# A change to a kernel

A Trainium2 kernel in Tile for eight cores. Each change is traced through the code before it is run; then its result is given, and at the end why.

## The inputs

From the reference program:

~~~python
kernel_name = 'mk_perceiver_d1_seqx_r2_65d08a'
~~~

The reference program's inputs, by name, type and shape, before any split over the cores:

~~~text
x: bfloat16 [16, 64, 512]
ctx_1024: bfloat16 [16, 1601, 512]
L0_xattn_Wq: bfloat16 [512, 512]
L0_xattn_bq: bfloat16 [512]
L0_xattn_Wk: bfloat16 [512, 512]
L0_xattn_bk: bfloat16 [512]
L0_xattn_Wv: bfloat16 [512, 512]
L0_xattn_bv: bfloat16 [512]
L0_attn_Wq: bfloat16 [64, 512]
L0_attn_Wk: bfloat16 [64, 512]
L0_attn_Wphi: bfloat16 [64]
L0_attn_Wy_w: bfloat16 [512, 512]
L0_attn_Wy_b: bfloat16 [512]
L0_attn_We_w: bfloat16 [512, 64]
L0_attn_We_b: bfloat16 [512]
L0_ffn_gate_weight: bfloat16 [8, 512]
L0_ffn_e_score_correction_bias: bfloat16 [8]
L0_ffn_gate_proj: bfloat16 [8, 256, 512]
L0_ffn_up_proj: bfloat16 [8, 256, 512]
L0_ffn_down_proj: bfloat16 [8, 512, 256]
~~~

## The kernel

This version passes the check below.

~~~python
import concourse.bass as bass
import concourse.tile as tile
from concourse import mybir
from concourse.kernels.custom_comms.mesh import tile_mesh_allgather_device
from concourse.masks import make_identity
F32 = mybir.dt.float32
BF = mybir.dt.bfloat16
HF = mybir.dt.float16
ACT = mybir.ActivationFunctionType
ALU = mybir.AluOpType
AX = mybir.AxisListType
CORES = ("core_a", "core_b", "hbm")
T = 1601
NC_FULL = 12
TAIL = T - NC_FULL * 128
def input_shard_spec():
    return {
        "x": (CORES, None, None),
        "ctx_1024": (CORES, None, None),
        "L0_ffn_gate_proj": (CORES, None, None),
        "L0_ffn_up_proj": (CORES, None, None),
        "L0_ffn_down_proj": (CORES, None, None),
    }
def kernel(tc, ins, outs):
    nc = tc.nc
    out = outs[0]
    RG = [list(range(8))]
    with tc.sbuf_pool(name="sb", bufs=1) as sb:
        def st(shape, dt, name):
            return sb.tile(shape, dt, name=name)
        s1_cm = tc.sbuf_pool(name="s1", bufs=1)
        s1 = s1_cm.__enter__()
        def st1(shape, dt, name):
            return s1.tile(shape, dt, name=name)
        ident = st([128, 128], BF, "ident")
        identf = st([128, 128], F32, "identf")
        make_identity(nc, ident[:])
        make_identity(nc, identf[:])
        identh = st([128, 128], HF, "identh")
        nc.vector.tensor_copy(out=identh[:], in_=ident[:])
        epsr = st([128, 1], F32, "epsr")
        nc.vector.memset(epsr[:], 1e-8)
        neps = st([128, 1], F32, "neps")
        nc.vector.memset(neps[:], -1e-4)
        mhalf = st([128, 1], F32, "mhalf")
        nc.vector.memset(mhalf[:], -0.5)
        lneps = st([128, 1], F32, "lneps")
        nc.vector.memset(lneps[:], 1e-5)
        ones = st([128, 128], BF, "ones")
        nc.vector.memset(ones[:], 1.0)
        wsrc = st([128, 512], BF, "wsrc")
        nc.vector.memset(wsrc[:], 0.0)
        bqp = st([128, 512], BF, "bqp")
        nc.vector.memset(bqp[:], 0.0)
        bvp = st([128, 512], BF, "bvp")
        nc.vector.memset(bvp[:], 0.0)
        bya = st([128, 512], BF, "bya")
        nc.vector.memset(bya[:], 0.0)
        wph2 = st([128, 2], BF, "wph2")
        nc.vector.memset(wph2[:], 0.0)
        x_sb = st([128, 512], BF, "x_sb")
        nc.sync.dma_start(out=x_sb[:], in_=ins["x"].rearrange("b s d -> (b s) d"))
        nc.scalar.dma_start(out=bqp[0:1, :], in_=ins["L0_xattn_bq"][None, :])
        wg = st([128, 2, 512], BF, "wg")
        nc.sync.dma_start(out=wg[:], in_=ins["L0_ffn_gate_proj"][0].rearrange("(c p) d -> p c d", p=128))
        wu = st([128, 2, 512], BF, "wu")
        nc.sync.dma_start(out=wu[:], in_=ins["L0_ffn_up_proj"][0].rearrange("(c p) d -> p c d", p=128))
        wd = st([128, 4, 256], BF, "wd")
        nc.sync.dma_start(out=wd[:], in_=ins["L0_ffn_down_proj"][0].rearrange("(c p) d -> p c d", p=128))
        wq = st1([128, 4, 512], BF, "wq")
        nc.sync.dma_start(out=wq[:], in_=ins["L0_xattn_Wq"].rearrange("(c p) d -> p c d", p=128))
        wk = st1([128, 4, 512], BF, "wk")
        nc.sync.dma_start(out=wk[:], in_=ins["L0_xattn_Wk"].rearrange("(c p) d -> p c d", p=128))
        ctx = [st1([128, 13, 512], BF, f"ctx{b}") for b in range(2)]
        cin = ins["ctx_1024"]
        def load_ctx(g):
            for b in range(2):
                nc.sync.dma_start(
                    out=ctx[b][:, 4 * g : 4 * g + 4, :],
                    in_=cin[b, 0:1536, :].rearrange("(p c) d -> p c d", c=12)[:, 4 * g : 4 * g + 4, :],
                )
        load_ctx(0)
        load_ctx(1)
        load_ctx(2)
        for b in range(2):
            nc.sync.dma_start(out=ctx[b][0:TAIL, 12, :], in_=cin[b, 1536:T, :])
        gw = st([8, 512], BF, "gw")
        ebias = st([128, 8], BF, "ebias")
        nc.sync.dma_start(out=bvp[0:1, :], in_=ins["L0_xattn_bv"][None, :])
        nc.sync.dma_start(out=bya[0:1, :], in_=ins["L0_attn_Wy_b"][None, :])
        nc.sync.dma_start(out=bya[1:2, :], in_=ins["L0_attn_We_b"][None, :])
        for b in range(2):
            nc.sync.dma_start(out=wph2[64 * b : 64 * b + 64, b : b + 1], in_=ins["L0_attn_Wphi"][:, None])
        nc.sync.dma_start(out=gw[:], in_=ins["L0_ffn_gate_weight"][:, :])
        nc.sync.dma_start(out=ebias[:], in_=ins["L0_ffn_e_score_correction_bias"][None, :].broadcast_to([128, 8]))
        wv = st1([128, 4, 512], BF, "wv")
        nc.sync.dma_start(out=wv[:], in_=ins["L0_xattn_Wv"].rearrange("(c p) d -> p c d", p=128))
        wa = st([128, 512], BF, "wa")
        nc.sync.dma_start(out=wa[0:64, :], in_=ins["L0_attn_Wq"][:, :])
        nc.sync.dma_start(out=wa[64:128, :], in_=ins["L0_attn_Wk"][:, :])
        wy = st([128, 4, 512], BF, "wy")
        nc.sync.dma_start(out=wy[:], in_=ins["L0_attn_Wy_w"].rearrange("(c p) d -> p c d", p=128))
        we = st([128, 4, 64], BF, "we")
        nc.sync.dma_start(out=we[:], in_=ins["L0_attn_We_w"].rearrange("(c p) d -> p c d", p=128))
        def act_copy(out, in_):
            nc.scalar.activation(out=out, in_=in_, func=ACT.Copy)
        dve_copy = nc.vector.tensor_copy
        ENG = mybir.EngineType
        def split(src, hi, lo):
            act_copy(hi, src)
            nc.vector.tensor_tensor(out=lo, in0=src, in1=hi, op=ALU.subtract)
        def k4(ap):
            return ap.rearrange("p (k t) -> p k t", k=4)
        ps_cm = tc.psum_pool(name="ps", bufs=2)
        ps = ps_cm.__enter__()
        def tr_tile(dt=BF):
            return ps.tile([128, 1024], dt, name="tr", tag="tr", bufs=3)
        def mm_tile():
            return ps.tile([128, 512], F32, name="mm", tag="mm", bufs=2)
        def warm(p, n):
            for _ in range(n):
                nc.tensor.matmul(p[:], lhsT=wsrc[:, 0:128], rhs=wsrc[:], start=True, stop=True)
        def warm_mm(n):
            warm(mm_tile(), n)
        def warm_tr(n):
            if n:
                warm(ps.tile([128, 512], F32, name="trw", tag="tr", bufs=3), n)
        def tr_half(w, wT, kk, cp):
            p = tr_tile()
            for k in range(2):
                for c in range(4):
                    o = k * 512 + c * 128
                    nc.tensor.transpose(p[:, o : o + 128], w[:, c, 128 * (2 * kk + k) : 128 * (2 * kk + k) + 128], ident[:])
            cp(out=wT[:, 2 * kk : 2 * kk + 2, :], in_=p[:].rearrange("p (k e) -> p k e", k=2))
        sched_cm = tc.manual_schedule(engines={ENG.PE, ENG.Activation, ENG.DVE})
        sched_cm.__enter__()
        wps = mm_tile()
        warm(wps, 8)
        xn = st1([128, 512], F32, "xn")
        st1_ = st([128, 6], F32, "st1_")
        mv1 = st([128, 2], F32, "mv1")
        rs1 = st([128, 1], F32, "rs1")
        nc.vector.bn_stats(out=st1_[:], in_=x_sb[:])
        nc.vector.bn_aggr(out=mv1[:], in_=st1_[:])
        nc.vector.tensor_scalar(out=rs1[:], in0=mv1[:, 1:2], scalar1=1e-5, scalar2=None, op0=ALU.add)
        nc.gpsimd.tensor_tensor(out=rs1[:], in0=rs1[:], in1=mhalf[:], op=ALU.pow)
        sel = st([128, 64, 64], HF, "sel")
        nc.gpsimd.tensor_copy(out=sel[0:64], in_=identh[0:64, 0:64].unsqueeze(2).broadcast_to([64, 64, 64]))
        nc.gpsimd.tensor_copy(out=sel[64:128], in_=identh[64:128, 64:128].unsqueeze(1).broadcast_to([64, 64, 64]))
        wT = st([128, 3072], BF, "wT")
        wAll = st([128, 8, 3072], BF, "wAll")
        def expert_tr(w, o0, nk, nc_, cp):
            p = tr_tile()
            for k in range(nk):
                for c in range(nc_):
                    o = (k * nc_ + c) * 128
                    nc.tensor.transpose(p[:, o : o + 128], w[:, c, 128 * k : 128 * k + 128], ident[:])
            cp(out=wT[:, o0 : o0 + 1024], in_=p[:])
        expert_tr(wg, 0, 4, 2, act_copy)
        expert_tr(wu, 1024, 4, 2, act_copy)
        wqT = st1([128, 4, 512], BF, "wqT")
        tr_half(wq, wqT, 0, act_copy)
        nc.vector.tensor_scalar(out=xn[:], in0=x_sb[:], scalar1=mv1[:, 0:1], scalar2=rs1[:], op0=ALU.subtract, op1=ALU.mult)
        xnTh = st([128, 4, 128], HF, "xnTh")
        xnTl = st([128, 4, 128], HF, "xnTl")
        p = mm_tile()
        for k in range(4):
            nc.tensor.transpose(p[:, 128 * k : 128 * k + 128], xn[:, 128 * k : 128 * k + 128], identf[:])
        tr_half(wq, wqT, 1, dve_copy)
        split(k4(p[:]), xnTh[:], xnTl[:])
        warm_tr(1)
        qTh = st([128, 4, 128], BF, "qTh")
        qTl = st([128, 4, 128], BF, "qTl")
        p = mm_tile()
        for e in range(4):
            o = p[:, 128 * e : 128 * e + 128]
            for n, s in enumerate((xnTh, xnTl)):
                for k in range(4):
                    nc.tensor.matmul(o, lhsT=wqT[:, k, 128 * e : 128 * e + 128], rhs=s[:, k, :], start=(n == 0 and k == 0), stop=False)
            nc.tensor.matmul(o, lhsT=bqp[:, 128 * e : 128 * e + 128], rhs=ones[:], start=False, stop=True)
        split(k4(p[:]), qTh[:], qTl[:])
        ctxT = [st1([128, 4, T], BF, f"ctxT{b}") for b in range(2)]
        def ctx_tr(b, c, cp):
            p = tr_tile()
            for k in range(4):
                for ci in range(2):
                    o = k * 256 + ci * 128
                    nc.tensor.transpose(p[:, o : o + 128], ctx[b][:, c + ci, 128 * k : 128 * k + 128], ident[:])
            cp(out=ctxT[b][:, :, 128 * c : 128 * c + 256], in_=k4(p[:]))
        def tail_tr(b, cp):
            p = tr_tile()
            for k in range(4):
                nc.tensor.transpose(p[:, 128 * k : 128 * k + TAIL], ctx[b][0:TAIL, 12, 128 * k : 128 * k + 128], ident[0:TAIL, 0:TAIL])
            cp(out=ctxT[b][:, :, 1536:T], in_=k4(p[:, 0:512])[:, :, 0:TAIL])
        P = st1([128, T], HF, "P")
        PT = st1([128, 13, 128], HF, "PT")
        nmt = st([128, 4], F32, "nmt")
        nm1 = st([128, 1], F32, "nm1")
        nm2 = st([128, 1], F32, "nm2")
        nm = st([128, 1], F32, "nm")
        corr = st([128, 1], F32, "corr")
        tot = st([128, 2], F32, "tot")
        sums = st([128, 4], F32, "sums")
        rsum = st([128, 1], F32, "rsum")
        crs = st([128, 1], F32, "crs")
        a1 = st1([128, 512], F32, "a1")
        att = st1([128, 512], HF, "att")
        attTh = st1([128, 4, 128], HF, "attTh")
        wvT = st1([128, 4, 512], BF, "wvT")
        x1 = st([128, 512], F32, "x1")
        waT = st([128, 4, 128], BF, "waT")
        wyT = st([128, 4, 512], BF, "wyT")
        weT = st([128, 512], BF, "weT")
        gwT = st([128, 4, 8], BF, "gwT")
        gwTf = st([128, 4, 8], F32, "gwTf")
        psS_cm = tc.psum_pool(name="psS", bufs=1)
        psS = psS_cm.__enter__()
        def s_tile():
            return psS.tile([128, 512], F32, name="S", tag="S", bufs=3)
        qkh = st([128, 4, 128], BF, "qkh")
        qkl = st([128, 4, 128], BF, "qkl")
        def width(n):
            return 512 if n < 3 else TAIL
        def scores(n):
            S = s_tile()
            w = width(n)
            for m, s in enumerate((qkh, qkl)):
                for k in range(4):
                    for b in range(2):
                        nc.tensor.matmul(
                            S[64 * b : 64 * b + 64, 0:w],
                            lhsT=s[:, k, 64 * b : 64 * b + 64],
                            rhs=ctxT[b][:, k, 512 * n : 512 * n + w],
                            start=(m == 0 and k == 0), stop=(m == 1 and k == 3),
                        )
            return S
        def maxes(S, n):
            nc.vector.tensor_reduce(out=nmt[:, n : n + 1], in_=S[:, 0 : width(n)], axis=AX.X, op=ALU.max, negate=True)
        def exps(S, n, bias):
            nc.scalar.activation(out=P[:, 512 * n : 512 * n + width(n)], in_=S[:, 0 : width(n)], func=ACT.Exp, bias=bias, accum_out=sums[:, n : n + 1])
        def pts(n, cp):
            p = tr_tile(HF)
            if n < 3:
                for c in range(4):
                    nc.tensor.transpose(p[:, 128 * c : 128 * c + 128], P[:, 512 * n + 128 * c : 512 * n + 128 * c + 128], identh[:])
                cp(out=PT[:, 4 * n : 4 * n + 4, :], in_=k4(p[:, 0:512]))
            else:
                nc.tensor.transpose(p[0:TAIL, 0:128], P[:, 1536:T], identh[:])
                cp(out=PT[0:TAIL, 12, :], in_=p[0:TAIL, 0:128])
        def avs(av, c0, c1, first, last):
            for c in range(c0, c1):
                w = 128 if c < 12 else TAIL
                for b in range(2):
                    nc.tensor.matmul(av[64 * b : 64 * b + 64, :], lhsT=PT[0:w, c, 64 * b : 64 * b + 64], rhs=ctx[b][0:w, c, :], start=(first and c == c0), stop=(last and c == c1 - 1))
        ctx_tr(0, 0, act_copy)
        ctx_tr(0, 2, dve_copy)
        p = mm_tile()
        for d in range(4):
            o = p[:, 128 * d : 128 * d + 128]
            for n, s in enumerate((qTh, qTl)):
                for e in range(4):
                    nc.tensor.matmul(o, lhsT=wk[:, e, 128 * d : 128 * d + 128], rhs=s[:, e, :], start=(n == 0 and e == 0), stop=(n == 1 and e == 3))
        split(k4(p[:]), qkh[:], qkl[:])
        ctx_tr(1, 0, act_copy)
        ctx_tr(1, 2, dve_copy)
        ctx_tr(0, 4, act_copy)
        S0 = scores(0)
        ctx_tr(0, 6, dve_copy)
        ctx_tr(1, 4, act_copy)
        ctx_tr(1, 6, dve_copy)
        maxes(S0, 0)
        S1 = scores(1)
        maxes(S1, 1)
        nc.vector.tensor_tensor(out=nm1[:], in0=nmt[:, 0:1], in1=nmt[:, 1:2], op=ALU.min)
        expert_tr(wd, 2048, 2, 4, act_copy)
        tile_mesh_allgather_device(tc, wAll[:], wT[:], "R p f -> S p R f", replica_groups=RG)
        exps(S0, 0, nm1[:])
        ctx_tr(0, 8, dve_copy)
        ctx_tr(1, 8, dve_copy)
        exps(S1, 1, nm1[:])
        ctx_tr(0, 10, dve_copy)
        ctx_tr(1, 10, act_copy)
        pts(0, dve_copy)
        pts(1, dve_copy)
        S2 = scores(2)
        tail_tr(0, act_copy)
        tail_tr(1, act_copy)
        tr_half(wv, wvT, 0, act_copy)
        maxes(S2, 2)
        S3 = scores(3)
        av1 = mm_tile()
        avs(av1, 0, 8, True, True)
        maxes(S3, 3)
        nc.vector.tensor_tensor(out=nm2[:], in0=nm1[:], in1=nmt[:, 2:3], op=ALU.min)
        nc.vector.tensor_tensor(out=nm[:], in0=nm2[:], in1=nmt[:, 3:4], op=ALU.min)
        exps(S2, 2, nm[:])
        exps(S3, 3, nm[:])
        nc.scalar.activation(out=corr[:], in_=nm1[:], func=ACT.Exp, scale=-1.0, bias=nm[:])
        nc.vector.tensor_reduce(out=tot[:], in_=sums[:].rearrange("p (h n) -> p h n", h=2), axis=AX.X, op=ALU.add)
        nc.vector.scalar_tensor_tensor(out=rsum[:], in0=tot[:, 0:1], scalar=corr[:], in1=tot[:, 1:2], op0=ALU.mult, op1=ALU.add)
        nc.vector.reciprocal(out=rsum[:], in_=rsum[:])
        nc.vector.tensor_tensor(out=crs[:], in0=rsum[:], in1=corr[:], op=ALU.mult)
        pts(2, dve_copy)
        pts(3, dve_copy)
        nc.scalar.activation(out=a1[:], in_=av1[:], func=ACT.Copy, scale=crs[:])
        p = tr_tile()
        for k in range(4):
            nc.tensor.transpose(p[:, 128 * k : 128 * k + 128], wa[:, 128 * k : 128 * k + 128], ident[:])
        act_copy(waT[:], k4(p[:, 0:512]))
        av2 = mm_tile()
        avs(av2, 8, 13, True, True)
        tr_half(wv, wvT, 1, act_copy)
        p = tr_tile()
        for k in range(4):
            nc.tensor.transpose(p[:, 8 * k : 8 * k + 8], gw[:, 128 * k : 128 * k + 128], ident[0:8, 0:8])
        act_copy(gwTf[:], p[:, 0:32].rearrange("p (k t) -> p k t", k=4))
        x1p = s_tile()
        for h in range(2):
            cs_ = slice(256 * h, 256 * h + 256)
            nc.tensor.matmul(x1p[:, cs_], lhsT=ident[:], rhs=x_sb[:, cs_], start=(h == 0), stop=False)
            nc.tensor.matmul(x1p[:, cs_], lhsT=ones[:], rhs=bvp[:, cs_], start=False, stop=False)
        p2 = tr_tile(HF)
        pwy = tr_tile()
        def wy_tr(p, kk):
            for k in range(2):
                for c in range(4):
                    o = k * 512 + c * 128
                    nc.tensor.transpose(p[:, o : o + 128], wy[:, c, 128 * (2 * kk + k) : 128 * (2 * kk + k) + 128], ident[:])
        def wy_copy(p, kk, cp):
            cp(out=wyT[:, 2 * kk : 2 * kk + 2, :], in_=p[:].rearrange("p (k e) -> p k e", k=2))
        wy_tr(pwy, 0)
        for h in range(2):
            cs_ = slice(256 * h, 256 * h + 256)
            nc.vector.scalar_tensor_tensor(out=att[:, cs_], in0=av2[:, cs_], scalar=rsum[:], in1=a1[:, cs_], op0=ALU.mult, op1=ALU.add)
            for k in (2 * h, 2 * h + 1):
                nc.tensor.transpose(p2[:, 128 * k : 128 * k + 128], att[:, 128 * k : 128 * k + 128], identh[:])
        for h in range(2):
            cs_ = slice(256 * h, 256 * h + 256)
            dve_copy(out=attTh[:, 2 * h : 2 * h + 2, :], in_=p2[:, cs_].rearrange("p (k t) -> p k t", k=2))
        dum = st([128, 1], F32, "dum")
        nc.scalar.activation(out=dum[:], in_=epsr[:], func=ACT.Sqrt)
        wy_copy(pwy, 0, act_copy)
        st2 = st([128, 2, 6], F32, "st2")
        mv2 = st([128, 2], F32, "mv2")
        rs2 = st([128, 1], F32, "rs2")
        for k in range(4):
            for h in range(2):
                cs_ = slice(256 * h, 256 * h + 256)
                nc.tensor.matmul(x1p[:, cs_], lhsT=attTh[:, k, :], rhs=wvT[:, k, cs_], start=False, stop=(k == 3 and h == 1))
        for h in range(2):
            nc.vector.bn_stats(out=st2[:, h, :], in_=x1p[:, 256 * h : 256 * h + 256])
        nc.vector.bn_aggr(out=mv2[:], in_=st2[:])
        nc.scalar.activation(out=rs2[:], in_=mv2[:, 1:2], func=ACT.Sqrt, bias=lneps[:])
        nc.vector.reciprocal(out=rs2[:], in_=rs2[:])
        n2 = st([128, 512], HF, "n2")
        n2Th = st([128, 4, 128], HF, "n2Th")
        pwy = tr_tile()
        wy_tr(pwy, 1)
        pwe = tr_tile()
        for b in range(2):
            for c in range(4):
                nc.tensor.transpose(pwe[64 * b : 64 * b + 64, 128 * c : 128 * c + 128], we[:, c, :], ident[:])
        warm_mm(3)
        p2 = tr_tile(HF)
        for h in range(2):
            cs_ = slice(256 * h, 256 * h + 256)
            nc.vector.tensor_scalar(out=n2[:, cs_], in0=x1p[:, cs_], scalar1=mv2[:, 0:1], scalar2=rs2[:], op0=ALU.subtract, op1=ALU.mult)
            for k in (2 * h, 2 * h + 1):
                nc.tensor.transpose(p2[:, 128 * k : 128 * k + 128], n2[:, 128 * k : 128 * k + 128], identh[:])
        act_copy(x1[:], x1p[:])
        for h in range(2):
            cs_ = slice(256 * h, 256 * h + 256)
            dve_copy(out=n2Th[:, 2 * h : 2 * h + 2, :], in_=p2[:, cs_].rearrange("p (k t) -> p k t", k=2))
        act_copy(weT[:], pwe[:, 0:512])
        psS_cm.__exit__(None, None, None)
        s1_cm.__exit__(None, None, None)
        s2_cm = tc.sbuf_pool(name="s2", bufs=1, reuse_waits="tile")
        s2_ = s2_cm.__enter__()
        def s2p(shape, dt, name):
            return s2_.tile(shape, dt, name=name)
        ps2_cm = tc.psum_pool(name="ps2", bufs=1, reuse_waits="tile")
        ps2 = ps2_cm.__enter__()
        def z_tile():
            return ps2.tile([128, 512], F32, name="zp", tag="zp", bufs=2)
        qkp = mm_tile()
        for k in range(4):
            for b in range(2):
                for w in range(2):
                    nc.tensor.matmul(
                        qkp[64 * w : 64 * w + 64, 64 * b : 64 * b + 64],
                        lhsT=n2Th[:, k, 64 * b : 64 * b + 64], rhs=waT[:, k, 64 * w : 64 * w + 64],
                        start=(k == 0 and b == 0), stop=(k == 3 and b == 1))
        qk2h = st([128, 128], HF, "qk2h")
        nc.vector.tensor_copy(out=qk2h[:], in_=qkp[:, 0:128])
        Z = s2p([128, 64, 64], HF, "Z")
        E = s2p([128, 64, 64], HF, "E")
        ET = s2p([128, 32, 128], HF, "ET")
        R = st([128, 32, 2, 2], HF, "R")
        sT = st([128, 64], F32, "sT")
        nmx = st([64, 2], F32, "nmx")
        ex = st([64, 128], F32, "ex")
        den = st([64, 2], F32, "den")
        pn = st([64, 128], HF, "pn")
        vy = [st([128, 512], HF, f"vy{b}") for b in range(2)]
        Ewh = st([128, 2, 64], HF, "Ewh")
        for t in (R, Ewh):
            nc.gpsimd.memset(t[:], 0.0)
        x2 = st([128, 512], F32, "x2")
        sps = ps2.tile([128, 64], F32, name="sps")
        selv = sel[:].rearrange("p i j -> p (i j)")
        Zv = Z[:].rearrange("p i j -> p (i j)")
        Ev = E[:].rearrange("p i j -> p (i j)")
        def z(ch):
            zp = z_tile()
            for b in range(2):
                nc.tensor.matmul(zp[64 * b : 64 * b + 64, :], lhsT=qk2h[:, 64 * b : 64 * b + 64], rhs=selv[:, 512 * ch : 512 * ch + 512], start=True, stop=True)
            nc.vector.tensor_scalar(out=Zv[:, 512 * ch : 512 * ch + 512], in0=zp[:], scalar1=0.0, scalar2=None, op0=ALU.max)
        def sq(c0, c1):
            nc.scalar.activation(out=Ev[:, 512 * c0 : 512 * c1], in_=Zv[:, 512 * c0 : 512 * c1], func=ACT.Sqrt, bias=epsr[:])
        def s_mms(ch):
            for ip in range(4 * ch, 4 * ch + 4):
                nc.tensor.matmul(sps[:, 2 * ip : 2 * ip + 2], lhsT=Ev[:, 128 * ip : 128 * ip + 128], rhs=wph2[:], start=True, stop=True)
        def e_trs(p, ch):
            for ip in range(4 * ch, 4 * ch + 4):
                o = 128 * (ip % 8)
                nc.tensor.transpose(p[:, o : o + 128], Ev[:, 128 * ip : 128 * ip + 128], identh[:])
        def et_copy(p, pr, cp):
            cp(out=ET[:, 8 * pr : 8 * pr + 8, :], in_=p[:].rearrange("p (i t) -> p i t", i=8))
        def vy_mms(b):
            p = mm_tile()
            for d in range(2):
                nc.tensor.matmul(p[64 * d : 64 * d + 64, :], lhsT=ones[:, 0:64], rhs=bya[:], start=True, stop=False)
            for k in range(4):
                for d in range(2):
                    nc.tensor.matmul(p[64 * d : 64 * d + 64, :], lhsT=n2Th[:, k, 64 * b : 64 * b + 64], rhs=wyT[:, k, :], start=False, stop=(k == 3))
            return p
        z(0)
        sq(0, 1)
        z(1)
        sq(1, 2)
        wy_copy(pwy, 1, act_copy)
        z(2)
        z(3)
        sq(2, 4)
        s_mms(0)
        s_mms(1)
        e0 = tr_tile(HF)
        e_trs(e0, 0)
        e_trs(e0, 1)
        z(4)
        z(5)
        sq(4, 6)
        et_copy(e0, 0, dve_copy)
        s_mms(2)
        s_mms(3)
        z(6)
        e1 = tr_tile(HF)
        e_trs(e1, 2)
        e_trs(e1, 3)
        z(7)
        sq(6, 7)
        sq(7, 8)
        vp0 = vy_mms(0)
        s_mms(4)
        s_mms(5)
        e2 = tr_tile(HF)
        e_trs(e2, 4)
        e_trs(e2, 5)
        et_copy(e1, 1, dve_copy)
        s_mms(6)
        s_mms(7)
        dve_copy(out=sT[:], in_=sps[:])
        nc.scalar.activation(out=dum[:], in_=epsr[:], func=ACT.Exp)
        e3 = tr_tile(HF)
        e_trs(e3, 6)
        e_trs(e3, 7)
        p = z_tile()
        nc.tensor.transpose(p[0:64, 0:128], sT[:], identf[:])
        nc.vector.tensor_reduce(out=nmx[:], in_=p[0:64, 0:128].rearrange("p (h j) -> p h j", h=2), axis=AX.X, op=ALU.max, negate=True)
        for h in range(2):
            nc.scalar.activation(out=ex[:, 64 * h : 64 * h + 64], in_=p[0:64, 64 * h : 64 * h + 64], func=ACT.Exp, bias=nmx[:, h : h + 1], accum_out=den[:, h : h + 1])
        x2p = z_tile()
        nc.tensor.matmul(x2p[:], lhsT=identf[:], rhs=x1[:], start=True, stop=False)
        et_copy(e2, 2, dve_copy)
        nc.vector.tensor_scalar(out=den[:], in0=den[:], scalar1=1e-9, scalar2=None, op0=ALU.add)
        nc.vector.reciprocal(out=den[:], in_=den[:])
        nc.vector.tensor_tensor(
            out=pn[:].rearrange("p (h j) -> p h j", h=2), in0=ex[:].rearrange("p (h j) -> p h j", h=2),
            in1=den[:].unsqueeze(2).broadcast_to([64, 2, 64]), op=ALU.mult)
        act_copy(vy[0][:], vp0[:])
        et_copy(e3, 3, act_copy)
        p = tr_tile(HF)
        nc.tensor.transpose(p[:, 0:64], pn[:], identh[0:64, 0:64])
        pv = p[:, 0:64].rearrange("p (i b) -> p i b", b=2)
        dve_copy(out=R[0:64, :, 0, :], in_=pv[0:64])
        dve_copy(out=R[64:128, :, 1, :], in_=pv[64:128])
        vp1 = vy_mms(1)
        ewp = ps.tile([128, 64, 2], F32, name="ewp", tag="mm", bufs=2)
        for ip in range(32):
            nc.tensor.matmul(
                ewp[:, 2 * ip : 2 * ip + 2, :], lhsT=ET[:, ip, :],
                rhs=R[:, ip, :, :].rearrange("p h b -> p (h b)"), start=True, stop=True)
        nc.vector.tensor_scalar(out=Ewh[0:64, 0, :], in0=ewp[0:64, :, 0], scalar1=-1e-4, scalar2=None, op0=ALU.add)
        nc.scalar.activation(out=Ewh[64:128, 1, :], in_=ewp[64:128, :, 1], func=ACT.Identity, bias=neps[64:128, :])
        act_copy(vy[1][:], vp1[:])
        for b in range(2):
            nc.tensor.matmul(x2p[64 * b : 64 * b + 64, :], lhsT=R[:].rearrange("p i h b -> p (i h) b")[:, :, b], rhs=vy[b][:], start=False, stop=False)
        for h in range(2):
            for b in range(2):
                cs_ = slice(256 * h, 256 * h + 256)
                nc.tensor.matmul(x2p[64 * b : 64 * b + 64, cs_], lhsT=Ewh[:, b, :], rhs=weT[:, cs_], start=False, stop=(h == 1))
        st3 = st([128, 2, 6], F32, "st3")
        mv3 = st([128, 2], F32, "mv3")
        rs3 = st([128, 1], F32, "rs3")
        for h in range(2):
            nc.vector.bn_stats(out=st3[:, h, :], in_=x2p[:, 256 * h : 256 * h + 256])
        nc.vector.bn_aggr(out=mv3[:], in_=st3[:])
        nc.vector.tensor_scalar(out=rs3[:], in0=mv3[:, 1:2], scalar1=1e-5, scalar2=None, op0=ALU.add)
        nc.gpsimd.tensor_tensor(out=rs3[:], in0=rs3[:], in1=mhalf[:], op=ALU.pow)
        act_copy(x2[:], x2p[:])
        warm_tr(5)
        n3 = s2p([128, 512], F32, "n3")
        n3Th = s2p([128, 4, 128], HF, "n3Th")
        n3T = s2p([128, 4, 128], F32, "n3T")
        pn3 = [mm_tile(), ps.tile([128, 512], F32, name="trn", tag="tr", bufs=3)]
        for h in range(2):
            cs_ = slice(256 * h, 256 * h + 256)
            nc.vector.tensor_scalar(out=n3[:, cs_], in0=x2p[:, cs_], scalar1=mv3[:, 0:1], scalar2=rs3[:], op0=ALU.subtract, op1=ALU.mult)
            for k in range(2):
                kk = 2 * h + k
                nc.tensor.transpose(pn3[h][:, 128 * k : 128 * k + 128], n3[:, 128 * kk : 128 * kk + 128], identf[:])
            act_copy(n3Th[:, 2 * h : 2 * h + 2, :], pn3[h][:, 0:256].rearrange("p (k t) -> p k t", k=2))
        for h in range(2):
            dve_copy(out=n3T[:, 2 * h : 2 * h + 2, :], in_=pn3[h][:, 0:256].rearrange("p (k t) -> p k t", k=2))
        ps2_cm.__exit__(None, None, None)
        ps_cm.__exit__(None, None, None)
        ps3_cm = tc.psum_pool(name="ps3", bufs=2, reuse_waits="tile")
        ps3 = ps3_cm.__enter__()
        def mm_tile():
            return ps3.tile([128, 512], F32, name="mm3", tag="mm3")
        def gate_up(g, n):
            pp = ps3.tile([128, 512], F32, name=("pg", "pu")[n], tag=("pg", "pu")[n], bufs=(2, 3)[n])
            for e in range(2):
                for c in range(2):
                    o = e * 256 + c * 128
                    for k in range(4):
                        b0 = 1024 * n + 256 * k + 128 * c
                        nc.tensor.matmul(pp[:, o : o + 128], lhsT=wAll[:, 2 * g + e, b0 : b0 + 128], rhs=n3Th[:, k, :], start=(k == 0), stop=(k == 3))
            return pp
        def v4(ap):
            return ap.rearrange("p (e c t) -> p e c t", e=2, c=2)
        def h_tiles():
            return [s2_.tile([128, 512], BF, name=nm_, tag=nm_, bufs=3) for nm_ in ("sl", "uc", "hT")]
        def cb(g):
            return comb[:, 2 * g : 2 * g + 2, :].unsqueeze(2).broadcast_to([128, 2, 2, 128])
        sg = st([128, 8], F32, "sg")
        ch = st([128, 8], F32, "ch")
        gs = st([128, 8], F32, "gs")
        top = st([128, 8], F32, "top")
        t1 = st([128, 8], F32, "t1")
        t2 = st([128, 8], F32, "t2")
        tmp = st([128, 8], F32, "tmp")
        cw = st([128, 8], F32, "cw")
        cs = st([128, 1], F32, "cs")
        cwb = st([128, 8], BF, "cwb")
        cwT = st([8, 128], BF, "cwT")
        comb = s2p([128, 8, 128], BF, "comb")
        BIG = 1e30
        nc.gpsimd.memset(gs[:], -BIG)
        nc.gpsimd.memset(t1[:], 2 * BIG)
        nc.gpsimd.memset(t2[:], 2 * BIG)
        pu0 = gate_up(0, 1)
        lg = mm_tile()
        for k in range(4):
            nc.tensor.matmul(lg[:, 0:8], lhsT=n3T[:, k, :], rhs=gwTf[:, k, :], start=(k == 0), stop=(k == 3))
        pg0 = gate_up(0, 0)
        pu1 = gate_up(1, 1)
        pg1 = gate_up(1, 0)
        pu2 = gate_up(2, 1)
        nc.vector.tensor_scalar(out=sg[:], in0=lg[:, 0:8], scalar1=-1.0, scalar2=80.0, op0=ALU.mult, op1=ALU.min)
        nc.scalar.activation(out=sg[:], in_=sg[:], func=ACT.Exp)
        nc.vector.tensor_scalar(out=sg[:], in0=sg[:], scalar1=1.0, scalar2=None, op0=ALU.add)
        nc.vector.reciprocal(out=sg[:], in_=sg[:])
        nc.vector.tensor_tensor(out=ch[:], in0=sg[:], in1=ebias[:], op=ALU.add)
        chv = ch[:].rearrange("p (g t) -> p g t", t=2)
        nc.vector.tensor_tensor(out=gs[:, 0:4], in0=chv[:, :, 0], in1=chv[:, :, 1], op=ALU.add)
        nc.vector.max(out=top[:], in_=gs[:])
        nc.vector.tensor_copy(out=t1[:, 0:2], in_=top[:, 0:2])
        nc.vector.match_replace(out=gs[:], in_to_replace=t1[:], in_values=gs[:], imm_value=BIG)
        nc.vector.scalar_tensor_tensor(
            out=tmp[:].rearrange("p (g t) -> p g t", t=2),
            in0=gs[:, 0:4].unsqueeze(2).broadcast_to([128, 4, 2]), scalar=BIG, in1=chv, op0=ALU.is_equal, op1=ALU.mult)
        nc.vector.max(out=top[:], in_=tmp[:])
        nc.vector.tensor_copy(out=t2[:, 0:2], in_=top[:, 0:2])
        nc.vector.match_replace(out=tmp[:], in_to_replace=t2[:], in_values=tmp[:], imm_value=BIG)
        nc.vector.scalar_tensor_tensor(out=cw[:], in0=tmp[:], scalar=BIG, in1=sg[:], op0=ALU.is_equal, op1=ALU.mult, accum_out=cs[:])
        nc.vector.tensor_scalar(out=cs[:], in0=cs[:], scalar1=1e-20, scalar2=None, op0=ALU.add)
        nc.vector.reciprocal(out=cs[:], in_=cs[:])
        nc.vector.tensor_scalar(out=cwb[:], in0=cw[:], scalar1=cs[:], scalar2=None, op0=ALU.mult)
        sl0, uc0, h0 = h_tiles()
        nc.scalar.activation(out=sl0[:], in_=pg0[:], func=ACT.Silu)
        nc.vector.tensor_tensor(out=uc0[:], in0=sl0[:], in1=pu0[:], op=ALU.mult)
        sl1, uc1, h1 = h_tiles()
        nc.scalar.activation(out=sl1[:], in_=pg1[:], func=ACT.Silu)
        p = ps3.tile([128, 1024], BF, name="trc", tag="mm3")
        nc.tensor.transpose(p[0:8, 0:128], cwb[:], ident[:])
        act_copy(cwT[:], p[0:8, 0:128])
        nc.vector.tensor_tensor(out=uc1[:], in0=sl1[:], in1=pu1[:], op=ALU.mult)
        pg2 = gate_up(2, 0)
        for h in range(2):
            p = mm_tile()
            for e in range(4):
                nc.tensor.matmul(p[:, 128 * e : 128 * e + 128], lhsT=ident[0:8, 4 * h + e : 4 * h + e + 1].broadcast_to([8, 128]), rhs=cwT[:], start=True, stop=True)
            (dve_copy if h == 0 else nc.scalar.copy)(out=comb[:, 4 * h : 4 * h + 4, :], in_=p[:].rearrange("p (e t) -> p e t", e=4))
        nc.vector.tensor_tensor(out=v4(h0[:]), in0=v4(uc0[:]), in1=cb(0), op=ALU.mult)
        nc.vector.tensor_tensor(out=v4(h1[:]), in0=v4(uc1[:]), in1=cb(1), op=ALU.mult)
        sl2, uc2, h2 = h_tiles()
        nc.vector.tensor_tensor(out=v4(uc2[:]), in0=v4(pu2[:]), in1=cb(2), op=ALU.mult)
        nc.scalar.activation(out=sl2[:], in_=pg2[:], func=ACT.Silu)
        nc.vector.tensor_tensor(out=h2[:], in0=sl2[:], in1=uc2[:], op=ALU.mult)
        ys = [ps3.tile([128, 256], F32, name="y", bufs=1), ps3.tile([128, 256], F32, name="y1", tag="mm3")]
        def down(g, hT, halves, first, last):
            for e in range(2):
                for c in range(2):
                    for h in halves:
                        b0 = 2048 + 512 * c + 256 * h
                        nc.tensor.matmul(
                            ys[h][:], lhsT=hT[:, 256 * e + 128 * c : 256 * e + 128 * c + 128],
                            rhs=wAll[:, 2 * g + e, b0 : b0 + 256],
                            start=(first and e == 0 and c == 0), stop=(last and e == 1 and c == 1))
        pu3 = gate_up(3, 1)
        pg3 = gate_up(3, 0)
        down(0, h0, (0, 1), True, False)
        sl3, uc3, h3 = h_tiles()
        nc.vector.tensor_tensor(out=v4(uc3[:]), in0=v4(pu3[:]), in1=cb(3), op=ALU.mult)
        nc.scalar.activation(out=sl3[:], in_=pg3[:], func=ACT.Silu)
        nc.vector.tensor_tensor(out=h3[:], in0=sl3[:], in1=uc3[:], op=ALU.mult)
        down(1, h1, (0, 1), False, False)
        down(2, h2, (0, 1), False, False)
        wo = s2p([128, 512], BF, "wo")
        for h in range(2):
            cs_ = slice(256 * h, 256 * h + 256)
            down(3, h3, (h,), False, True)
            nc.vector.tensor_tensor(out=wo[:, cs_], in0=ys[h][:], in1=x2[:, cs_], op=ALU.add)
        ps3_cm.__exit__(None, None, None)
        sched_cm.__exit__(None, None, None)
        every = s2_.tile([128, 8, 512], BF, name="every")
        tile_mesh_allgather_device(tc, every[:], wo[:], "R p f -> S p R f", replica_groups=RG)
        nc.sync.dma_start(out=out.rearrange("(r b) s d -> (b s) r d", r=8), in_=every[:])
        s2_cm.__exit__(None, None, None)
~~~

## The check

Each version is built for the chip and then run in the instruction-level simulator with its race detector on. The run must end, and the outputs must be finite and agree with the reference within bounds. A version can fail by a data race, a semaphore race, a deadlock, NaN or inf, wrong values, a read of memory that it has not written, or a refusal by the build. The simulator fills memory that was never written with NaN and refuses most reads of bytes that still belong to an earlier tile. Tile gives a tile its slot at its first write; tiles of one tag take their slots in the order in which the code first writes them, while other ready work may be reordered; a deadlock over slots is found when the kernel is built.

## Change 1, to the kernel above

~~~diff
--- before.py
+++ after.py
@@ -2,6 +2,7 @@
 import concourse.tile as tile
 from concourse import mybir
 from concourse.kernels.custom_comms.mesh import tile_mesh_allgather_device
+from concourse.libnrt import PhysicalAddress, get_dma_mask_from_physical, logical_to_physical_core_id
 from concourse.masks import make_identity
 F32 = mybir.dt.float32
 BF = mybir.dt.bfloat16
@@ -212,7 +213,6 @@
         wyT = st([128, 4, 512], BF, "wyT")
         weT = st([128, 512], BF, "weT")
         gwT = st([128, 4, 8], BF, "gwT")
-        gwTf = st([128, 4, 8], F32, "gwTf")
         psS_cm = tc.psum_pool(name="psS", bufs=1)
         psS = psS_cm.__enter__()
         def s_tile():
@@ -300,7 +300,7 @@
         nc.vector.scalar_tensor_tensor(out=rsum[:], in0=tot[:, 0:1], scalar=corr[:], in1=tot[:, 1:2], op0=ALU.mult, op1=ALU.add)
         nc.vector.reciprocal(out=rsum[:], in_=rsum[:])
         nc.vector.tensor_tensor(out=crs[:], in0=rsum[:], in1=corr[:], op=ALU.mult)
-        pts(2, dve_copy)
+        pts(2, act_copy)
         pts(3, dve_copy)
         nc.scalar.activation(out=a1[:], in_=av1[:], func=ACT.Copy, scale=crs[:])
         p = tr_tile()
@@ -310,10 +310,6 @@
         av2 = mm_tile()
         avs(av2, 8, 13, True, True)
         tr_half(wv, wvT, 1, act_copy)
-        p = tr_tile()
-        for k in range(4):
-            nc.tensor.transpose(p[:, 8 * k : 8 * k + 8], gw[:, 128 * k : 128 * k + 128], ident[0:8, 0:8])
-        act_copy(gwTf[:], p[:, 0:32].rearrange("p (k t) -> p k t", k=4))
         x1p = s_tile()
         for h in range(2):
             cs_ = slice(256 * h, 256 * h + 256)
@@ -328,18 +324,18 @@
                     nc.tensor.transpose(p[:, o : o + 128], wy[:, c, 128 * (2 * kk + k) : 128 * (2 * kk + k) + 128], ident[:])
         def wy_copy(p, kk, cp):
             cp(out=wyT[:, 2 * kk : 2 * kk + 2, :], in_=p[:].rearrange("p (k e) -> p k e", k=2))
-        wy_tr(pwy, 0)
         for h in range(2):
             cs_ = slice(256 * h, 256 * h + 256)
             nc.vector.scalar_tensor_tensor(out=att[:, cs_], in0=av2[:, cs_], scalar=rsum[:], in1=a1[:, cs_], op0=ALU.mult, op1=ALU.add)
             for k in (2 * h, 2 * h + 1):
                 nc.tensor.transpose(p2[:, 128 * k : 128 * k + 128], att[:, 128 * k : 128 * k + 128], identh[:])
+        wy_tr(pwy, 0)
         for h in range(2):
             cs_ = slice(256 * h, 256 * h + 256)
             dve_copy(out=attTh[:, 2 * h : 2 * h + 2, :], in_=p2[:, cs_].rearrange("p (k t) -> p k t", k=2))
         dum = st([128, 1], F32, "dum")
         nc.scalar.activation(out=dum[:], in_=epsr[:], func=ACT.Sqrt)
-        wy_copy(pwy, 0, act_copy)
+        wy_copy(pwy, 0, dve_copy)
         st2 = st([128, 2, 6], F32, "st2")
         mv2 = st([128, 2], F32, "mv2")
         rs2 = st([128, 1], F32, "rs2")
@@ -349,6 +345,7 @@
                 nc.tensor.matmul(x1p[:, cs_], lhsT=attTh[:, k, :], rhs=wvT[:, k, cs_], start=False, stop=(k == 3 and h == 1))
         for h in range(2):
             nc.vector.bn_stats(out=st2[:, h, :], in_=x1p[:, 256 * h : 256 * h + 256])
+        act_copy(x1[:], x1p[:])
         nc.vector.bn_aggr(out=mv2[:], in_=st2[:])
         nc.scalar.activation(out=rs2[:], in_=mv2[:, 1:2], func=ACT.Sqrt, bias=lneps[:])
         nc.vector.reciprocal(out=rs2[:], in_=rs2[:])
@@ -356,22 +353,24 @@
         n2Th = st([128, 4, 128], HF, "n2Th")
         pwy = tr_tile()
         wy_tr(pwy, 1)
+        wy_copy(pwy, 1, act_copy)
         pwe = tr_tile()
         for b in range(2):
             for c in range(4):
                 nc.tensor.transpose(pwe[64 * b : 64 * b + 64, 128 * c : 128 * c + 128], we[:, c, :], ident[:])
-        warm_mm(3)
+        p = mm_tile()
+        warm(p, 5)
         p2 = tr_tile(HF)
         for h in range(2):
             cs_ = slice(256 * h, 256 * h + 256)
-            nc.vector.tensor_scalar(out=n2[:, cs_], in0=x1p[:, cs_], scalar1=mv2[:, 0:1], scalar2=rs2[:], op0=ALU.subtract, op1=ALU.mult)
+            nc.vector.tensor_scalar(out=n2[:, cs_], in0=x1[:, cs_], scalar1=mv2[:, 0:1], scalar2=rs2[:], op0=ALU.subtract, op1=ALU.mult)
             for k in (2 * h, 2 * h + 1):
                 nc.tensor.transpose(p2[:, 128 * k : 128 * k + 128], n2[:, 128 * k : 128 * k + 128], identh[:])
-        act_copy(x1[:], x1p[:])
         for h in range(2):
             cs_ = slice(256 * h, 256 * h + 256)
             dve_copy(out=n2Th[:, 2 * h : 2 * h + 2, :], in_=p2[:, cs_].rearrange("p (k t) -> p k t", k=2))
         act_copy(weT[:], pwe[:, 0:512])
+        warm(p, 2)
         psS_cm.__exit__(None, None, None)
         s1_cm.__exit__(None, None, None)
         s2_cm = tc.sbuf_pool(name="s2", bufs=1, reuse_waits="tile")
@@ -392,6 +391,7 @@
                         start=(k == 0 and b == 0), stop=(k == 3 and b == 1))
         qk2h = st([128, 128], HF, "qk2h")
         nc.vector.tensor_copy(out=qk2h[:], in_=qkp[:, 0:128])
+        warm(p, 2)
         Z = s2p([128, 64, 64], HF, "Z")
         E = s2p([128, 64, 64], HF, "E")
         ET = s2p([128, 32, 128], HF, "ET")
@@ -406,6 +406,9 @@
         for t in (R, Ewh):
             nc.gpsimd.memset(t[:], 0.0)
         x2 = st([128, 512], F32, "x2")
+        every = [s2p([128, 8, 256], BF, f"every{h}") for h in range(2)]
+        for h in range(2):
+            nc.gpsimd.memset(every[h][:], 0.0)
         sps = ps2.tile([128, 64], F32, name="sps")
         selv = sel[:].rearrange("p i j -> p (i j)")
         Zv = Z[:].rearrange("p i j -> p (i j)")
@@ -426,21 +429,24 @@
                 nc.tensor.transpose(p[:, o : o + 128], Ev[:, 128 * ip : 128 * ip + 128], identh[:])
         def et_copy(p, pr, cp):
             cp(out=ET[:, 8 * pr : 8 * pr + 8, :], in_=p[:].rearrange("p (i t) -> p i t", i=8))
-        def vy_mms(b):
-            p = mm_tile()
-            for d in range(2):
-                nc.tensor.matmul(p[64 * d : 64 * d + 64, :], lhsT=ones[:, 0:64], rhs=bya[:], start=True, stop=False)
-            for k in range(4):
+        vps = {}
+        def vy_mms(b, ks):
+            if b not in vps:
+                vps[b] = mm_tile()
                 for d in range(2):
-                    nc.tensor.matmul(p[64 * d : 64 * d + 64, :], lhsT=n2Th[:, k, 64 * b : 64 * b + 64], rhs=wyT[:, k, :], start=False, stop=(k == 3))
-            return p
+                    nc.tensor.matmul(vps[b][64 * d : 64 * d + 64, :], lhsT=ones[:, 0:64], rhs=bya[:], start=True, stop=False)
+            for k in ks:
+                for d in range(2):
+                    nc.tensor.matmul(vps[b][64 * d : 64 * d + 64, :], lhsT=n2Th[:, k, 64 * b : 64 * b + 64], rhs=wyT[:, k, :], start=False, stop=(k == 3))
         z(0)
         sq(0, 1)
         z(1)
         sq(1, 2)
-        wy_copy(pwy, 1, act_copy)
+        vy_mms(0, (0, 1))
         z(2)
+        vy_mms(0, (2,))
         z(3)
+        vy_mms(0, (3,))
         sq(2, 4)
         s_mms(0)
         s_mms(1)
@@ -449,6 +455,7 @@
         e_trs(e0, 1)
         z(4)
         z(5)
+        vy_mms(1, (0, 1))
         sq(4, 6)
         et_copy(e0, 0, dve_copy)
         s_mms(2)
@@ -460,7 +467,7 @@
         z(7)
         sq(6, 7)
         sq(7, 8)
-        vp0 = vy_mms(0)
+        vy_mms(1, (2, 3))
         s_mms(4)
         s_mms(5)
         e2 = tr_tile(HF)
@@ -487,14 +494,14 @@
         nc.vector.tensor_tensor(
             out=pn[:].rearrange("p (h j) -> p h j", h=2), in0=ex[:].rearrange("p (h j) -> p h j", h=2),
             in1=den[:].unsqueeze(2).broadcast_to([64, 2, 64]), op=ALU.mult)
-        act_copy(vy[0][:], vp0[:])
         et_copy(e3, 3, act_copy)
+        act_copy(vy[0][:], vps[0][:])
+        act_copy(vy[1][:], vps[1][:])
         p = tr_tile(HF)
         nc.tensor.transpose(p[:, 0:64], pn[:], identh[0:64, 0:64])
         pv = p[:, 0:64].rearrange("p (i b) -> p i b", b=2)
         dve_copy(out=R[0:64, :, 0, :], in_=pv[0:64])
         dve_copy(out=R[64:128, :, 1, :], in_=pv[64:128])
-        vp1 = vy_mms(1)
         ewp = ps.tile([128, 64, 2], F32, name="ewp", tag="mm", bufs=2)
         for ip in range(32):
             nc.tensor.matmul(
@@ -502,36 +509,39 @@
                 rhs=R[:, ip, :, :].rearrange("p h b -> p (h b)"), start=True, stop=True)
         nc.vector.tensor_scalar(out=Ewh[0:64, 0, :], in0=ewp[0:64, :, 0], scalar1=-1e-4, scalar2=None, op0=ALU.add)
         nc.scalar.activation(out=Ewh[64:128, 1, :], in_=ewp[64:128, :, 1], func=ACT.Identity, bias=neps[64:128, :])
-        act_copy(vy[1][:], vp1[:])
         for b in range(2):
             nc.tensor.matmul(x2p[64 * b : 64 * b + 64, :], lhsT=R[:].rearrange("p i h b -> p (i h) b")[:, :, b], rhs=vy[b][:], start=False, stop=False)
         for h in range(2):
             for b in range(2):
                 cs_ = slice(256 * h, 256 * h + 256)
                 nc.tensor.matmul(x2p[64 * b : 64 * b + 64, cs_], lhsT=Ewh[:, b, :], rhs=weT[:, cs_], start=False, stop=(h == 1))
+        p = tr_tile()
+        for k in range(4):
+            nc.tensor.transpose(p[:, 8 * k : 8 * k + 8], gw[:, 128 * k : 128 * k + 128], ident[0:8, 0:8])
+        act_copy(gwT[:], p[:, 0:32].rearrange("p (k t) -> p k t", k=4))
         st3 = st([128, 2, 6], F32, "st3")
         mv3 = st([128, 2], F32, "mv3")
         rs3 = st([128, 1], F32, "rs3")
         for h in range(2):
             nc.vector.bn_stats(out=st3[:, h, :], in_=x2p[:, 256 * h : 256 * h + 256])
+        act_copy(x2[:], x2p[:])
         nc.vector.bn_aggr(out=mv3[:], in_=st3[:])
         nc.vector.tensor_scalar(out=rs3[:], in0=mv3[:, 1:2], scalar1=1e-5, scalar2=None, op0=ALU.add)
         nc.gpsimd.tensor_tensor(out=rs3[:], in0=rs3[:], in1=mhalf[:], op=ALU.pow)
-        act_copy(x2[:], x2p[:])
         warm_tr(5)
         n3 = s2p([128, 512], F32, "n3")
         n3Th = s2p([128, 4, 128], HF, "n3Th")
-        n3T = s2p([128, 4, 128], F32, "n3T")
+        n3Tl = s2p([128, 4, 128], HF, "n3Tl")
         pn3 = [mm_tile(), ps.tile([128, 512], F32, name="trn", tag="tr", bufs=3)]
         for h in range(2):
             cs_ = slice(256 * h, 256 * h + 256)
-            nc.vector.tensor_scalar(out=n3[:, cs_], in0=x2p[:, cs_], scalar1=mv3[:, 0:1], scalar2=rs3[:], op0=ALU.subtract, op1=ALU.mult)
+            nc.vector.tensor_scalar(out=n3[:, cs_], in0=x2[:, cs_], scalar1=mv3[:, 0:1], scalar2=rs3[:], op0=ALU.subtract, op1=ALU.mult)
             for k in range(2):
                 kk = 2 * h + k
                 nc.tensor.transpose(pn3[h][:, 128 * k : 128 * k + 128], n3[:, 128 * kk : 128 * kk + 128], identf[:])
             act_copy(n3Th[:, 2 * h : 2 * h + 2, :], pn3[h][:, 0:256].rearrange("p (k t) -> p k t", k=2))
         for h in range(2):
-            dve_copy(out=n3T[:, 2 * h : 2 * h + 2, :], in_=pn3[h][:, 0:256].rearrange("p (k t) -> p k t", k=2))
+            nc.vector.tensor_tensor(out=n3Tl[:, 2 * h : 2 * h + 2, :], in0=pn3[h][:, 0:256].rearrange("p (k t) -> p k t", k=2), in1=n3Th[:, 2 * h : 2 * h + 2, :], op=ALU.subtract)
         ps2_cm.__exit__(None, None, None)
         ps_cm.__exit__(None, None, None)
         ps3_cm = tc.psum_pool(name="ps3", bufs=2, reuse_waits="tile")
@@ -571,8 +581,9 @@
         nc.gpsimd.memset(t2[:], 2 * BIG)
         pu0 = gate_up(0, 1)
         lg = mm_tile()
-        for k in range(4):
-            nc.tensor.matmul(lg[:, 0:8], lhsT=n3T[:, k, :], rhs=gwTf[:, k, :], start=(k == 0), stop=(k == 3))
+        for n, s in enumerate((n3Th, n3Tl)):
+            for k in range(4):
+                nc.tensor.matmul(lg[:, 0:8], lhsT=s[:, k, :], rhs=gwT[:, k, :], start=(n == 0 and k == 0), stop=(n == 1 and k == 3))
         pg0 = gate_up(0, 0)
         pu1 = gate_up(1, 1)
         pg1 = gate_up(1, 0)
@@ -619,32 +630,42 @@
         nc.scalar.activation(out=sl2[:], in_=pg2[:], func=ACT.Silu)
         nc.vector.tensor_tensor(out=h2[:], in0=sl2[:], in1=uc2[:], op=ALU.mult)
         ys = [ps3.tile([128, 256], F32, name="y", bufs=1), ps3.tile([128, 256], F32, name="y1", tag="mm3")]
-        def down(g, hT, halves, first, last):
+        def down(g, hT, h):
             for e in range(2):
                 for c in range(2):
-                    for h in halves:
-                        b0 = 2048 + 512 * c + 256 * h
-                        nc.tensor.matmul(
-                            ys[h][:], lhsT=hT[:, 256 * e + 128 * c : 256 * e + 128 * c + 128],
-                            rhs=wAll[:, 2 * g + e, b0 : b0 + 256],
-                            start=(first and e == 0 and c == 0), stop=(last and e == 1 and c == 1))
+                    b0 = 2048 + 512 * c + 256 * h
+                    nc.tensor.matmul(
+                        ys[h][:], lhsT=hT[:, 256 * e + 128 * c : 256 * e + 128 * c + 128],
+                        rhs=wAll[:, 2 * g + e, b0 : b0 + 256],
+                        start=(g == 0 and e == 0 and c == 0), stop=(g == 3 and e == 1 and c == 1))
         pu3 = gate_up(3, 1)
         pg3 = gate_up(3, 0)
-        down(0, h0, (0, 1), True, False)
         sl3, uc3, h3 = h_tiles()
         nc.vector.tensor_tensor(out=v4(uc3[:]), in0=v4(pu3[:]), in1=cb(3), op=ALU.mult)
         nc.scalar.activation(out=sl3[:], in_=pg3[:], func=ACT.Silu)
         nc.vector.tensor_tensor(out=h3[:], in0=sl3[:], in1=uc3[:], op=ALU.mult)
-        down(1, h1, (0, 1), False, False)
-        down(2, h2, (0, 1), False, False)
-        wo = s2p([128, 512], BF, "wo")
-        for h in range(2):
-            cs_ = slice(256 * h, 256 * h + 256)
-            down(3, h3, (h,), False, True)
-            nc.vector.tensor_tensor(out=wo[:, cs_], in0=ys[h][:], in1=x2[:, cs_], op=ALU.add)
+        wo = [s2p([128, 256], BF, f"wo{h}") for h in range(2)]
+        for h in range(2):
+            for g, hT in enumerate((h0, h1, h2, h3)):
+                down(g, hT, h)
+            nc.vector.tensor_tensor(out=wo[h][:], in0=ys[h][:], in1=x2[:, 256 * h : 256 * h + 256], op=ALU.add)
         ps3_cm.__exit__(None, None, None)
         sched_cm.__exit__(None, None, None)
-        every = s2_.tile([128, 8, 512], BF, name="every")
-        tile_mesh_allgather_device(tc, every[:], wo[:], "R p f -> S p R f", replica_groups=RG)
-        nc.sync.dma_start(out=out.rearrange("(r b) s d -> (b s) r d", r=8), in_=every[:])
+        with tc.collective(replica_groups=RG, shared_outs=[e_[:] for e_ in every], sems=2) as cc:
+            for arm in tc.SwitchCoreId([ENG.Pool], n=128):
+                rank = arm.logical % 8
+                root = logical_to_physical_core_id(arm.logical - rank, 0)
+                to = PhysicalAddress.from_phys(root)
+                mask = get_dma_mask_from_physical(int(arm) % 128, root)
+                for h in range(2):
+                    cc.remote_dma(every[h][:, rank, :], wo[h][:], remote_sem=cc.sems[h], pid=to.pnc, routing_id=to.rid, dma_engine_mask=mask)
+                if rank == 0:
+                    chip = arm.logical
+                    inc = sum(
+                        bin(get_dma_mask_from_physical(logical_to_physical_core_id(chip + r, 0), root)).count("1") for r in range(8))
+                    for h in range(2):
+                        cc.wait_inc(cc.sems[h], inc, acquire=[every[h][:]])
+        ov = out.rearrange("(r b) s d -> (b s) r d", r=8)
+        for h in range(2):
+            nc.sync.dma_start(out=ov[:, :, 256 * h : 256 * h + 256], in_=every[h][:])
         s2_cm.__exit__(None, None, None)
~~~

### Trace

**Step 1. The hunks in order.**
- Import: three `concourse.libnrt` names.
- `gwTf` is dropped. `gwT` (BF, existing `sb` tile) takes its role, and the gw transposes move after the x2p matmuls (tag `tr`).
- `pts(2, ...)` moves its copy to ACT.
- `wy_tr(pwy, 0)` moves after the att transposes, and its copy moves to DVE.
- `act_copy(x1[:], x1p[:])` moves up, and n2 reads `x1`.
- `wy_copy(pwy, 1, act_copy)` moves up.
- `p = mm_tile()` is warmed three times (tag `mm`).
- `every` becomes two zeroed tiles in s2.
- `vy_mms` is split by k and keeps `vps` (tag `mm`). The vy copies move.
- x2 is copied earlier, and n3 reads `x2`.
- `n3T` F32 becomes `n3Tl` HF. The logits use a hi/lo pair.
- `down` loses its `halves` argument, and all its calls move behind h3 (tags `hT`, `y`, `mm3`).
- `wo` becomes two tiles.
- The final allgather becomes remote DMAs to rank 0 with two semaphores.

**Step 2. Tag `tr` around wy.** Does the new first-write order stall? First writes now run p2, pwy, second pwy, pwe, second p2, with three slots. pwe needs the first p2 released, and its readers are the two `attTh` copies on DVE. The second p2 needs the first pwy released, and its reader is `wy_copy(pwy, 0, dve_copy)`. That copy precedes bn_stats on DVE and needs only PE work already written above it. No loop forms here.

**Step 3. x1 moved.** n2 reads `in0=x1[:, cs_]`. Who writes it? `act_copy(x1[:], x1p[:])` does, after the last x1p matmul and now ahead of the n2 lines. bn_stats on DVE and this copy on ACT both read one bank. The Trainium skill says that reads by two engines on one bank × quadrant collide, but both accesses are of the single tile `x1p`, whose same-bank pairs on two engines are ordered automatically. Closed.

**Step 4. Tag `mm`, two slots.** From av1 on, first writes are av1, av2, p, qkp, vps[0], vps[1], ewp, pn3[0].
- p takes av1's slot, freed by the `a1` copy. qkp takes av2's, freed by the att operations.
- `warm(p, 2)` is last called after the `qk2h` copy and before `z(0)`, so p ends there. `p` still names this tile, because no line in between assigns `p`.
- vps[0] starts after `z(1)` and vps[1] after `z(5)`. By then p has no accessor left and qkp waits only on the `qk2h` read.
- ewp needs a vps slot. `act_copy(vy[0][:], vps[0][:])` and the vy[1] copy stand before it and need only PE work written earlier.

The slots turn over without a cycle.

**Step 5. The vy sums.** For b=0 the calls are k=(0,1), (2,), (3,), and for b=1 they are (0,1), (2,3). The bias matmul with `start=True` is issued once per d. Partitions 0–63 and 64–127 are different quadrants, so neither clear touches the other's bits. wyT k=2,3 comes from `wy_copy(pwy, 1, act_copy)`, now written earlier. The sums are complete.

**Step 6. Router.** `n3Tl` is pn3 (PSUM) minus `n3Th` (SBUF), so only one tensor input lies in PSUM. `gwT` is written by `act_copy(gwT[:], ...)` before `lg`. The matmuls run n=0,k=0 start through n=1,k=3 stop, eight in all. An fp16 hi/lo pair against bf16 weights keeps roughly the F32 value. x2 is likewise copied before n3 reads it. The gw transposes take a `tr` slot freed by `et_copy(e2, 2, dve_copy)`. Nothing wrong is visible.

**Step 7. The down hunk and tag `hT`.** `h_tiles()` gives `bufs=3` to each of `sl`, `uc` and `hT`. Four groups are used: h0, h1, h2, h3. Written in order, h0, h1 and h2 fill slots 0, 1 and 2. h3 is first written by `nc.vector.tensor_tensor(out=h3[:], in0=sl3[:], in1=uc3[:], op=ALU.mult)`, so it needs one of those three released.

Which readers must finish first? The only readers are the `down` matmuls. Before the change, `down(0, h0, (0, 1), True, False)` made all eight reads of h0 ahead of any matmul on h3. Now the loop is:
- h=0: down(0,h0,0), down(1,h1,0), down(2,h2,0), down(3,h3,0);
- h=1: down(0,h0,1), down(1,h1,1), down(2,h2,1), down(3,h3,1).

The last reads of h0, h1 and h2 all lie in the h=1 pass. PE is inside `tc.manual_schedule(engines={ENG.PE, ENG.Activation, ENG.DVE})`, so its order is taken as written. The Trainium skill adds that matmuls start and complete in program order.

Follow the waits: matmul 13 on PE (g=3, e=0, c=0, h=0) reads h3. The write of h3 on DVE waits for a free `hT` slot. The earliest release, h0's, needs matmuls 17–20 (g=0, h=1), which stand behind matmul 13 on PE. No other slot can serve, since h1 and h2 wait for matmuls 21–28. The cycle is closed on every schedule that keeps PE order.

**Step 8. Could anything break that cycle?** Does `sl3` or `uc3` matter? They reuse the slots of sl0 and uc0. sl0 was read by the uc0 multiply and uc0 by the h0 multiply, so those are free. `pu3` takes pu0's slot and `pg3` takes pg0's, both released by earlier reads. `ys[1]` takes an `mm3` slot after the comb copies. The only blocked resource is `hT`. Hoisting matmuls 17–20 above matmul 13 would avoid it, which a manual order on PE excludes.

**Step 9. The gather, briefly.** `every` is 2 × 4 KiB against 8 KiB before, and `n3Tl` is smaller than `n3T`, so space does not grow. Root waits `inc` on each of two separate semaphores, with the sum over r=0..7 including itself. Ranks 1–7 send to root only, so their `every` keeps zeros and their `out` is zero. Whether the check reads those copies is not in the printed lines. How `tc.collective` signals readiness is also not printed. Both come after step 7 in the program.

**Step 10. Weighing.** The `hT` slot cycle is certain under the written PE order and is met when the kernel is built, before any value could be compared. Zeros on the other cores would rank second, as wrong values. The forecast is a deadlock over slots: h3 waits for h0, and h0's last reader sits behind h3's first reader on PE.

Verdict before the run: it deadlocks (chance of passing: 6 in 100).

### Result

The version deadlocked.

~~~text
concourse.bass_interp.DeadlockException: Deadlock detected!
Tile hT_1242 (needed by I-1245, InstTensorTensor from kernel.py::646) is waiting for a slot of tag 'hT' (without tag= or offset=, a tile's tag is its name) of pool 's2' (bufs=3); all of that tag's slots are held by hT_1156, hT_1161, hT_1200.
If the tiles on a line above must be live at the same time, raise bufs= for their tag or give some of them another tag.
Core 0, ins I-1260, InstMatmult from kernel.py::637 deadlocked waiting for instruction I-1245, InstTensorTensor from kernel.py::646 to complete in instruction I-1260
Core 0, ins I-1261, InstMatmult from kernel.py::637 deadlocked waiting for instruction I-1245, InstTensorTensor from kernel.py::646 to complete in instruction I-1261
Core 0, ins I-1261, InstMatmult from kernel.py::637 deadlocked waiting for instruction I-1260, InstMatmult from kernel.py::637 to start in instruction I-1261
Core 0, ins I-1262, InstMatmult from kernel.py::637 deadlocked waiting for instruction I-1261, InstMatmult from kernel.py::637 to start in instruction I-1262
Core 0, ins I-1264, InstTensorTensor from kernel.py::651 deadlocked waiting for instruction I-1263, InstMatmult from kernel.py::637 to complete in instruction I-1264
Core 0, ins I-1264, InstTensorTensor from kernel.py::651 deadlocked waiting for instruction I-1245, InstTensorTensor from kernel.py::646 to start in instruction I-1264
Core 0, ins I-1265, InstMatmult from kernel.py::637 deadlocked waiting for ins
~~~

## Trying a fix

Step 7 found this fault. `hT_1242` is h3, written by I-1245 (line 646); `hT_1156`, `hT_1161` and `hT_1200` are h0, h1 and h2, holding all three slots. The matmuls I-1260 and I-1261 (line 637) read h3 ahead of the h=1 reads. A fourth `hT` slot keeps the new order of `down`.

~~~diff
--- before.py
+++ after.py
@@ -561,5 +561,5 @@
             return ap.rearrange("p (e c t) -> p e c t", e=2, c=2)
         def h_tiles():
-            return [s2_.tile([128, 512], BF, name=nm_, tag=nm_, bufs=3) for nm_ in ("sl", "uc", "hT")]
+            return [s2_.tile([128, 512], BF, name=nm_, tag=nm_, bufs=nb_) for nm_, nb_ in (("sl", 3), ("uc", 3), ("hT", 4))]
         def cb(g):
             return comb[:, 2 * g : 2 * g + 2, :].unsqueeze(2).broadcast_to([128, 2, 2, 128])
~~~

With four `hT` slots, h3 waits for no `down` matmul, so the half-by-half order can run. `sl` and `uc` keep three, since their reads precede reuse. The extra tile costs 1 KiB per partition: s2 comes to about 50 KiB, below the roughly 85 KiB that s1 held before it. The remaining risk is the gather to the root alone, hidden until now: the other cores output zeros, and its semaphore counts have not yet run. Chance of passing: 75 in 100.

The patched version passed the check.

The pass confirms that the fourth `hT` slot ends the deadlock, and with it the semaphore counts of the gather and the zeros on the other cores were accepted by this check; the patched version was not run on a chip. The patch cures the fault and keeps the change whole, at a cost of 1 KiB per partition. Issuing `down(0, h0, 1)` before the `down` of `h3` for h=0 is another place to mend.

## Why change 1 failed

A slot is free only after every accessor of its tile, which the message bears out. The old code had the same `bufs=3`. It was protected by `down(0, h0, (0, 1), True, False)`, which made all eight reads of `h0` before any matmul on `h3`.

On a chip. The build stops while the instructions are being ordered, so no program exists and nothing reaches a chip.

The trace in hindsight. The forecast was right, and by the real cause: step 7 decided it.

Step 8 says "`pg3` takes pg0's". Tag `pg` has two slots, so pg2 takes pg0's and pg3 takes pg1's, which the `sl1` Silu releases. Its conclusion that only `hT` is blocked stands.

Step 9 named a possible second fault: ranks 1–7 send only to the root, so their `every` stays zero. The patched version keeps those lines and passed, so the zeros do not fail this check. Step 9 also left the readiness signal of `tc.collective` open as unprinted, and the patched version passed with it. "Root waits `inc`" is loose: `cc.wait_inc` holds no engine by default, and the later reads of `every` wait for the count.

To carry over. When a loop nest over tiles of one tag is reordered so that each tile is read again in a later pass, count the tiles live at once against `bufs`. Then check whether a tile's last reader stands, in the fixed engine order, behind an instruction that waits, directly or through others, for the tile that needs its slot.
